# A change to a kernel

A Trainium2 kernel in raw Bass. Each change is traced through the code before it is run; then its result is given, and at the end why.

## The inputs

From the reference program:

~~~python
kernel_name = 'mk_decoder_preln_d1_seqx_r8_ff6b5f'
~~~

The reference program's inputs, by name, type and shape:

~~~text
x: float32 [2, 512, 128]
ctx_768: float32 [2, 154, 96]
L0_attn_w_qkv: float32 [128, 384]
L0_attn_w_proj: float32 [128, 128]
L0_attn_b_proj: float32 [128]
L0_xattn_norm_g: float32 [128]
L0_xattn_norm_b: float32 [128]
L0_xattn_tnorm_g: float32 [96]
L0_xattn_tnorm_b: float32 [96]
L0_xattn_Wq: float32 [128, 128]
L0_xattn_bq: float32 [128]
L0_xattn_Wk: float32 [96, 128]
L0_xattn_bk: float32 [128]
L0_xattn_Wv: float32 [96, 128]
L0_xattn_bv: float32 [128]
L0_ffn_rw1: float32 [128, 512]
L0_ffn_rb1: float32 [512]
L0_ffn_rw2: float32 [512, 8]
L0_ffn_rb2: float32 [8]
L0_ffn_ew1: float32 [8, 128, 512]
L0_ffn_eb1: float32 [8, 512]
L0_ffn_ew2: float32 [8, 512, 128]
L0_ffn_eb2: float32 [8, 128]
~~~

## The kernel

This version passes the check below. Parts that the changes do not touch are left out, as marked.

~~~python
from contextlib import ExitStack
import concourse.bass as bass
import numpy as np
from concourse import mybir
F32 = mybir.dt.float32
F16 = mybir.dt.float16
BF16 = mybir.dt.bfloat16
I32 = mybir.dt.int32
U32 = mybir.dt.uint32
ALU = mybir.AluOpType
ACT = mybir.ActivationFunctionType
AX = mybir.AxisListType
P = 128
B = 2
L = 512
D = 128
H = 16
DH = D // H
TT = L // P
NT = B * TT
HG = 4
G = H // HG
KC = L // P
NC = 154
CD = 96
NCB = NC - P
CW = P + 32
E = 8
F = 512
M = F // P
CAP = 512
EPS = 1e-5
SCALE = float(DH) ** -0.5
NB = 3
NS = 3
NP = 2
LIMIT = 60.0
SHIFT = 64.0
VROWS = 42
def weave(main, filler, per):
    out = []
    for step in main:
        out.append(step)
        for _ in range(per):
            if filler:
                out.append(filler.pop(0))
    return out
def blend(main, filler, rate, start):
    out = []
    due = 0.0
    filler = list(filler)
    for i, step in enumerate(main):
        out.append(step)
        due += rate if i >= start else 0
        while due >= 1 and filler:
            out.append(filler.pop(0))
            due -= 1
    return out + filler
R1, R1S, R2, R2S = 0.45, 0, 1.0, 0
def schedule():
    def attention(b):
        units = [(g, c) for g in range(G) for c in range(KC)]
        out = []
        for i, (g, c) in enumerate(units):
            out.append([("scores1", b, g, c)])
            if i > 0:
                out[-1].append(("values1", b, *units[i - 1]))
            if c == 0 and g > 0:
                out[-1].append(("out1", b, g - 1))
            if c == 1 and g > 0:
                out[-1].append(("heads1", b, g - 1))
        return out + [[("values1", b, *units[-1]), ("out1", b, G - 1)], [("heads1", b, G - 1)]]
    def after_attention(b):
        return [("joined", b), ("project", b), ("norm2", b), ("root", b), ("scale2", b), ("turn2", b),
                ("query2", b), ("sizes", b + B)] + [("spread2", b, g) for g in range(G)] + \
               [("flag", b + B), ("guard", b + B)]
    def cross(b):
        out = []
        for g in range(G + 1):
            if g < G:
                out.append(("scores2", b, g))
            if g > 0:
                out += [("values2", b, g - 1), ("out2", b, g - 1)]
            if g > 1:
                out.append(("heads2", b, g - 2))
        return out + [("heads2", b, G - 1)]
    def router(b):
        return [("norm3", b), ("root", b), ("scale3", b), ("turn3", b)] + [("router_hidden", b, m) for m in range(M)] + \
               [("logits", b), ("places", b), ("gates", b), ("bias_out", b)]
    def experts(b):
        out = []
        for e in range(E):
            out += [("hidden", b, e, m) for m in range(M)]
            if e > 0:
                out.append(("expert_out", b, e - 1))
        return out + [("expert_out", b, E - 1)]
    def flat(groups):
        return [s for g in groups for s in g]
    plan = [("norm1", 0), ("root", 0), ("scale1", 0), ("turn1", 0), ("qkv", 0), ("sizes", 0)] + \
           [("spread1", 0, g) for g in range(G)] + [("flag", 0), ("guard", 0)]
    early = [[("norm1", 1)], [("root", 1)], [("scale1", 1), ("vectors",)], [("turn1", 1), ("ctx_norm",)],
             [("qkv", 1), ("ctx_root",)], [("ctx_scale",)], [("ctx_turn",)], [("ctx_keys",), ("sizes", 1)],
# ... lines 103 to 105 left out
    second = attention(1)
    plan += [("guard", 1)]
    chain = [[s] for s in after_attention(0) + cross(0) + router(0)]
    plan += flat(blend(chain, second, R1, R1S))
    first = experts(0)
    chain = [[s] for s in after_attention(1) + cross(1) + router(1)]
    plan += flat(blend(chain, [[s] for s in first], R2, R2S))
    return plan + experts(1)
BANKS = {
    "vectors": ["vecT"], "turn1": ["xT"], "qkv": ["q", "k", "v"], "spread1": ["sq", "sk"], "sizes": ["size"],
    "flag": ["flag"], "ctx_turn": ["cT"], "ctx_keys": ["k2"], "ctx_spread": ["sk2"],
    "ctx_values": ["v2a", "v2b"],
    "heads1": ["oT"], "joined": ["aT"], "project": ["proj"], "turn2": ["x2T"], "query2": ["q2"], "spread2": ["sq2"],
    "heads2": ["oT2"], "turn3": ["x3T"], "router_hidden": ["r"], "logits": ["lg"],
    "places": ["pos"], "gates": ["gT"], "bias_out": ["b2"], "hidden": ["h"], "expert_out": ["y"],
}
def build(nc, x, ctx_in, w_qkv, w_proj, wq, rw1, rw2, ew1, ew2, eb2, wkv, vectors, rows, c_bias, c_full, c_half,
          out):
    plan = schedule()
    use = {}
    for step in plan:
# ... lines 127 to 139 left out
    for step in plan:
        if step[0] in ("scale1", "scale2", "scale3"):
            normed_tiles += TT
            normed_after[({"scale1": "xT", "scale2": "x2T", "scale3": "x3T"}[step[0]], step[1])] = normed_tiles
# ... lines 144 to 164 left out
    with ExitStack() as stack:
        def sb(name, shape, dt=F32):
            return stack.enter_context(nc.sbuf_tensor(name, shape, dt))
        def sem(name):
            return stack.enter_context(nc.semaphore(name))
        wqkv_s = sb("wqkv_s", [P, 3 * D])
        wproj_s = sb("wproj_s", [P, D])
        wq_s = sb("wq_s", [P, D])
        wkv_s = sb("wkv_s", [CD, 2 * D])
        wk_s, wv_s = wkv_s[:, 0:D], wkv_s[:, D:2 * D]
        rw1_s = sb("rw1_s", [P, F])
        rw2_s = sb("rw2_s", [P, M, E])
        ew1_s = sb("ew1_s", [P, E, F])
        ew2_s = sb("ew2_s", [P, E, M, D])
        eb2_s = sb("eb2_s", [E, D])
        rows_s = sb("rows_s", [P, 2 * D + E])
        bproj_s, bv_s, rb2_s = rows_s[:, 0:D], rows_s[:, D:2 * D], rows_s[:, 2 * D:2 * D + E]
        vec_s = sb("vec_s", [VROWS, P])
        col_s = sb("col_s", [P, VROWS])
        bias_s = sb("bias_s", [P, KC, L])
# ... lines 185 to 193 left out
        xT_s = sb("xT_s", [P, B * L])
# ... lines 195 to 212 left out
        prob_s = sb("prob_s", [P, NP, HG, L])
# ... lines 214 to 219 left out
        x1_s = sb("x1_s", [P, NT, D])
# ... lines 221 to 230 left out
        topf_s = sb("topf_s", [P, NT, 2])
        lg_s = sb("lg_s", [P, NT, E])
        pick_s = sb("pick_s", [P, NT, 2, E])
        picks_s = sb("picks_s", [P, NT, E], F16)
        pr_s = sb("pr_s", [P, NT, 4])
        gate_s = sb("gate_s", [P, NT, E])
        gate2_s = sb("gate2_s", [P, NT, 2, E])
        keep_s = sb("keep_s", [P, NT, E])
        gateT_s = sb("gateT_s", [E, B, L])
        rT_s = prob2_s[:, 0, :, :]
        hT_s = sb("hT_s", [P, 2, M, L])
        bank = [stack.enter_context(nc.psum_tensor(f"bank{i}", [P, 512], F32)) for i in range(NB)]
        sbank = [stack.enter_context(nc.psum_tensor(f"sbank{i}", [P, 512], F32)) for i in range(NS)]
        obank = stack.enter_context(nc.psum_tensor("obank", [P, 512], F32))
        obank2 = stack.enter_context(nc.psum_tensor("obank2", [P, 512], F32))
        in_x = sem("in_x")
        in_first = sem("in_first")
        in_attn = sem("in_attn")
        in_ctx = sem("in_ctx")
        in_cross = sem("in_cross")
        in_router = sem("in_router")
        in_e1 = [sem(f"in_e1_{e}") for e in range(E)]
        in_e2 = [sem(f"in_e2_{e}") for e in range(E)]
        full = [sem(f"bank_full{i}") for i in range(NB)]
        moved = [sem(f"bank_moved{i}") for i in range(NB)]
        s_full = [sem(f"scores_full{i}") for i in range(NS)]
        s_moved = [sem(f"scores_moved{i}") for i in range(NS)]
        hi_done = sem("hi_done")
        biased = sem("biased")
        slot_used = sem("slot_used")
# ... lines 261 to 270 left out
        o_moved = sem("o_moved")
        o2_moved = sem("o2_moved")
# ... lines 273 to 289 left out
        stored = sem("stored")
        def bank_of(key):
            return bank[use[key] % NB]
        def take(pe, key):
            n = use[key]
            if n >= NB:
                pe.wait_ge(moved[n % NB], n // NB)
            return bank[n % NB]
        def filled(key):
            return full[use[key] % NB]
        def wait_full(eng, key):
            n = use[key]
            eng.wait_ge(full[n % NB], n // NB + 1)
            return bank[n % NB]
        def emptied(key):
            return moved[use[key] % NB]
        def wait_moved(eng, key):
            n = use[key]
            eng.wait_ge(moved[n % NB], n // NB + 1)
        def tiles(b):
            return slice(b * TT, (b + 1) * TT)
        def too_large(eng, call):
            wait_moved(eng, ("flag", call))
            return eng.value_load(flag_s[0:1, call:call + 1], min_val=0, max_val=64)
        def operands(call):
            b = call % B
            if call < B:
                return lambda r, g: q16_s[r, b, g, :], lambda r, g: k16_s[r, b, g, :], L
            return lambda r, g: q16_s[r, b, g, :], lambda r, g: k2_s[r, g, b, 0:NC], NC
        block = stack.enter_context(nc.Block())
        @block.sync
        def _(sp):
            sp.dma_start(x_s[:, 0:TT, :], x[0].rearrange("(t p) d -> p t d", p=P)).then_inc(in_x, 16)
            sp.dma_start(wqkv_s[:, :], w_qkv).then_inc(in_first, 16)
            sp.dma_start(half_s[:, :], c_half).then_inc(in_first, 16)
            sp.dma_start(x_s[:, TT:NT, :], x[1].rearrange("(t p) d -> p t d", p=P)).then_inc(in_x, 16)
            sp.dma_start(bias_s[:, :, :], c_bias).then_inc(in_attn, 16)
            sp.dma_start(vec_s[:, :], vectors).then_inc(in_ctx, 16)
            sp.dma_start(ctx_s[:, :, 0, :], ctx_in[:, 0:P, :].rearrange("b k c -> k b c")).then_inc(in_ctx, 16)
            sp.dma_start(ctx_s[0:NCB, :, 1, :], ctx_in[:, P:NC, :].rearrange("b k c -> k b c")).then_inc(in_ctx, 16)
            sp.dma_start(rows_s[:, :], rows.partition_broadcast(P)).then_inc(in_cross, 16)
            sp.dma_start(wkv_s[:, :], wkv).then_inc(in_cross, 16)
            sp.dma_start(wproj_s[:, :], w_proj).then_inc(in_cross, 16)
            sp.dma_start(wq_s[:, :], wq).then_inc(in_cross, 16)
            sp.dma_start(rw1_s[:, :], rw1).then_inc(in_router, 16)
            sp.dma_start(rw2_s[:, :, :], rw2.rearrange("(m p) e -> p m e", p=P)).then_inc(in_router, 16)
            sp.dma_start(eb2_s[:, :], eb2).then_inc(in_router, 16)
            for e in range(E):
                sp.dma_start(ew1_s[:, e, :], ew1[e]).then_inc(in_e1[e], 16)
                sp.dma_start(ew2_s[:, e, :, :], ew2[e].rearrange("(m p) c -> p m c", p=P)).then_inc(in_e2[e], 16)
            def place_keys(n):
                b, g = divmod(n, G)
                wait_moved(sp, ("sk", b, g))
                if n >= 2:
                    last = score_no[(*divmod(n - 2, G), KC - 1, HG - 1)]
                    sp.wait_ge(s_full[last % NS], last // NS + 1)
                for j in range(HG):
                    r = slice(32 * j, 32 * j + 32)
                    sp.dma_start(kz_s[r, n % 2, j, :], k16_s[r, b, g, :]).then_inc(kz_ready[n % 2], 16)
            sp.wait_ge(kz_zero, 1)
            for step in plan:
                if step[0] == "spread1" and step[1:] == (0, 0):
                    place_keys(0)
                if step[0] == "scores1" and step[3] == 0 and step[1:3] != (B - 1, G - 1):
                    place_keys(step[1] * G + step[2] + 1)
                if step[0] == "guard":
                    call = step[1]
                    with sp.If(too_large(sp, call) > 0):
                        sp.wait_ge(halves[call], 2)
                        for part, half in enumerate((maxhi_s, maxlo_s)):
                            for g in range(G):
                                for j in range(HG):
                                    p = 32 * j + 3 * DH + part
                                    sp.dma_start(q16_s[p:p + 1, call % B, g, :],
                                                 half[HG * g + j:HG * g + j + 1, :]).then_inc(shifted[call], 16)
                if step[0] != "expert_out" or step[2] != E - 1:
                    continue
                b = step[1]
                wait_moved(sp, ("y", b, E - 1))
                sp.dma_start(out[b].rearrange("(t p) d -> p t d", p=P), x1_s[:, tiles(b), :]).then_inc(stored, 16)
            sp.wait_ge(stored, 16 * B)
        @block.gpsimd
        def _(pool):
            pool.memset(kz_s[:, :, :, :], 0.0).then_inc(kz_zero, 1)
            pool.memset(ones_s[:, :], 1.0).then_inc(ones_done, 1)
            pool.memset(v_s[:, :, :, :, DH:32], 0.0).then_inc(zeroed, 1)
            pool.memset(v2a_s[:, :, :, DH:32], 0.0).then_inc(zeroed, 1)
            pool.memset(v2b_s[:, :, :, DH:32], 0.0).then_inc(zeroed, 1)
            pool.memset(mv_s[:, NT:NT + 4, :], 1.0).then_inc(pads, 1)
            pool.memset(ctxT4_s[:, :, :, :], 0.0).then_inc(pads, 1)
            pool.memset(ctxT_s[:, :, :], 0.0).then_inc(pads, 1)
            pool.memset(k2hi_s[:, :, :], 0.0).then_inc(pads, 1)
            pool.memset(k2lo_s[:, :, :], 0.0).then_inc(pads, 1)
            pool.wait_ge(zeroed, 3)
            pool.memset(v_s[:, :, :, :, DH:DH + 1], 1.0).then_inc(zeroed, 1)
            pool.memset(v2a_s[:, :, :, DH:DH + 1], 1.0).then_inc(zeroed, 1)
            pool.memset(v2b_s[:, :, :, DH:DH + 1], 1.0).then_inc(zeroed, 1)
            def squares(call):
                b = call % B
                pool.wait_ge(hi_done, hi_after[call])
                pool.tensor_tensor(sq_s[:, call % B, 0, :], qhi_s[:, b, :], qhi_s[:, b, :], ALU.mult).then_inc(squared, 1)
                k, n = (khi_s[:, b, :], L) if call < B else (k2hi_s[:, b, 0:NC], NC)
                pool.tensor_tensor(sq_s[:, call % B, 1, 0:n], k, k, ALU.mult).then_inc(squared, 1)
            squares(0)
            pool.wait_ge(in_x, 32)
            pool.wait_ge(in_cross, 16 * 4)
            def add_bias(b):
                pool.wait_ge(xn_done, normed_after[("xT", b)])
                for t in range(b * TT, (b + 1) * TT):
                    pool.tensor_tensor(x_s[:, t, :], x_s[:, t, :], bproj_s, ALU.add).then_inc(xb_done, 1)
            add_bias(0)
            for step in plan:
                if step == ("turn1", 1):
                    add_bias(1)
                if step[0] == "sizes" and step[1] > 0:
                    squares(step[1])
        @block.scalar
        def _(act):
            act.dma_start(full_s[:, :], c_full).then_inc(in_first, 16)
            act.preload_act_table_set("natural_log_exp_and_others")
            COL = {"eb1": 0, "rb1": E * M, "norm_g": E * M + M, "norm_b": E * M + M + 1,
                   "bq": E * M + M + 2, "bk": E * M + M + 3}
            def column(name, i=0):
                return col_s[:, COL[name] + i:COL[name] + i + 1]
            def move(key, dst, src, func=ACT.Copy, **kw):
                wait_full(act, key)
                act.activation(dst, src, func, **kw).then_inc(emptied(key), 1)
            roots = 0
            def root(ts):
                act.wait_ge(var_done, roots + 1)
                act.activation(rstd_s[:, ts, 1], rstd_s[:, ts, 0], ACT.Ln).then_inc(root_done, 1)
                act.wait_ge(root_done, 2 * roots + 1)
                act.activation(rstd_s[:, ts, 2], rstd_s[:, ts, 1], ACT.Exp, scale=-0.5).then_inc(root_done, 1)
                return roots + 1
            for step in plan:
                stage, arg = step[0], step[1:]
                if stage == "root":
                    roots = root(tiles(*arg))
                elif stage == "ctx_root":
                    roots = root(slice(NT, NT + 4))
                if stage == "vectors":
                    move(("vecT",), col_s[:, 0:VROWS], bank_of(("vecT",))[:, 0:VROWS])
                elif stage == "turn1":
                    b, = arg
                    move(("xT", b), xT_s[:, b * L:(b + 1) * L], bank_of(("xT", b))[:, :])
                elif stage == "qkv":
                    b, = arg
                    for key, hi in (("q", qhi_s), ("k", khi_s)):
                        ps = wait_full(act, (key, b))
                        act.activation(hi[:, b, :], ps[:, :], ACT.Copy).then_inc(hi_done, 1)
                    ps = bank_of(("v", b))
                    act.wait_ge(zeroed, 4)
# ... lines 442 to 445 left out
                elif stage == "ctx_keys":
                    ps = wait_full(act, ("k2",))
                    act.wait_ge(pads, 5)
                    wait_moved(act, ("vecT",))
                    act.activation(k2hi_s[:, :, 0:NC], ps[:, 0:B * CW].rearrange("p (b k) -> p b k", b=B)[:, :, 0:NC],
                                   ACT.Identity, bias=column("bk")).then_inc(hi_done, 1)
                elif stage == "ctx_spread":
                    g, = arg
# ... lines 454 to 457 left out
                elif stage == "scores1":
                    b, g, c = arg
                    slot = slot_no[arg]
                    if slot >= NP:
                        act.wait_ge(slot_used, slot - NP + 1)
                    for j in range(HG):
                        n = score_no[(*arg, j)]
                        act.wait_ge(s_full[n % NS], n // NS + 1)
                        act.activation(prob_s[:, slot % NP, j, :], sbank[n % NS][:, :], ACT.Exp,
                                       scale=SCALE).then_inc(s_moved[n % NS], 1)
                elif stage == "scores2":
                    slot = slot2_no[arg]
# ... lines 470 to 473 left out
                    for j in range(HG + 1):
# ... lines 475 to 477 left out
                        act.activation(dst, sbank[n % NS][:, :], ACT.Exp,
                                       scale=SCALE).then_inc(s_moved[n % NS], 1)
                elif stage == "out1":
                    b, g = arg
                    n = group_no[arg]
                    act.wait_ge(slot_used, slot_no[(b, g, KC - 1)] + 1)
                    if n >= 2:
                        wait_full(act, ("oT", *divmod(n - 2, G)))
                    act.activation(o_s[:, n % 2, :], obank[:, :], ACT.Copy).then_inc(o_moved, 1)
                elif stage == "out2":
                    n = group2_no[arg]
                    act.wait_ge(slot2_used, slot2_no[arg] + 1)
                    if n >= 2:
                        wait_full(act, ("oT2", *divmod(n - 2, G)))
                    act.activation(o2_s[:, n % 2, :], obank2[:, :], ACT.Copy).then_inc(o2_moved, 1)
                elif stage == "joined":
                    b, = arg
                    move(("aT", b), xT_s[:, b * L:(b + 1) * L], bank_of(("aT", b))[:, :])
                elif stage == "query2":
                    b, = arg
                    ps = wait_full(act, ("q2", b))
                    act.activation(qhi_s[:, b, :], ps[:, :], ACT.Identity, bias=column("bq")).then_inc(hi_done, 1)
                elif stage == "spread2":
                    b, g = arg
# ... lines 502 to 509 left out
                    b, = arg
                    act.wait_ge(route_done, b + 1)
                    act.activation(pr_s[:, tiles(b), 1], pr_s[:, tiles(b), 0], ACT.Exp).then_inc(exp_done, 1)
                elif stage == "gates":
                    b, = arg
                    move(("gT", b), gateT_s[:, b, :], bank_of(("gT", b))[0:E, :])
                elif stage == "hidden":
                    b, e, m = arg
                    i = b * E + e
                    if i >= 2 and m == 0:
                        wait_full(act, ("y", (i - 2) // E, (i - 2) % E))
                    move(("h", b, e, m), hT_s[:, i % 2, m, :], bank_of(("h", b, e, m))[:, :], ACT.Relu,
                         bias=column("eb1", e * M + m))
        @block.vector
        def _(dve):
            counts = {"stats": 0, "aggr": 0, "rstd": 0, "root": 0, "hi": 0, "pick": 0, "gate": 0}
            def mean_var(src, rows, where):
                for i, s in enumerate(src):
                    dve.bn_stats(stats_s[0:rows[i], where + i, :], s).then_inc(stats_done, 1)
                counts["stats"] += len(src)
                dve.wait_ge(stats_done, counts["stats"])
                for i in range(len(src)):
                    dve.bn_aggr(mv_s[0:rows[i], where + i, :], stats_s[0:rows[i], where + i, :]).then_inc(aggr_done, 1)
                counts["aggr"] += len(src)
                dve.wait_ge(aggr_done, counts["aggr"])
            def step_rstd(ins):
                ins.then_inc(rstd_done, 1)
                counts["rstd"] += 1
                dve.wait_ge(rstd_done, counts["rstd"])
            def variance(ts, mul, add):
                dve.tensor_scalar(rstd_s[:, ts, 0], mv_s[:, ts, 1], mul, add, ALU.mult, ALU.add).then_inc(var_done, 1)
            def refine(ts):
                counts["root"] += 1
                dve.wait_ge(root_done, 2 * counts["root"])
                r = rstd_s[:, ts, 2]
                step_rstd(dve.tensor_tensor(rstd_s[:, ts, 1], r, r, ALU.mult))
                step_rstd(dve.scalar_tensor_tensor(out=rstd_s[:, ts, 3], in0=rstd_s[:, ts, 1], scalar=-0.5,
                                                   in1=rstd_s[:, ts, 0], op0=ALU.mult, op1=ALU.mult))
                step_rstd(dve.scalar_tensor_tensor(out=r, in0=rstd_s[:, ts, 3], scalar=1.5, in1=r,
                                                   op0=ALU.add, op1=ALU.mult))
            def measure(b, src, mul=1.0, add=EPS):
                ts = tiles(b)
                mean_var([src[:, t, :] for t in range(ts.start, ts.stop)], [P] * TT, ts.start)
                variance(ts, mul, add)
            def normalise(b, src):
                ts = tiles(b)
                refine(ts)
                for t in range(ts.start, ts.stop):
                    dve.tensor_scalar(xn_s[:, t, :], src[:, t, :], mv_s[:, t, 0:1], rstd_s[:, t, 2:3],
                                      ALU.subtract, ALU.mult).then_inc(xn_done, 1)
            def heads(key, kind, den, n, b, g):
                ps = wait_full(dve, (key, b, g))[:, :].rearrange("p (t j r) -> p t j r", t=TT, j=HG)
                dve.reciprocal(rden_s[:, kind, n, :, :], ps[:, :, :, DH]).then_inc(den, 1)
                dve.wait_ge(den, n + 1)
                dst = att_s[:, b, :, g * 32:(g + 1) * 32].rearrange("p t (j d) -> p t j d", j=HG)
                dve.tensor_tensor(dst, ps[:, :, :, 0:DH], rden_s[:, kind, n, :, :].unsqueeze(3).to_broadcast([P, TT, HG, DH]),
                                  ALU.mult).then_inc(emptied((key, b, g)), 1)
            def pick_step(ins):
                ins.then_inc(pick_done, 1)
                counts["pick"] += 1
                dve.wait_ge(pick_done, counts["pick"])
            def gate_step(ins):
                ins.then_inc(gate_done, 1)
                counts["gate"] += 1
                dve.wait_ge(gate_done, counts["gate"])
            for step in plan:
# ... lines 576 to 611 left out
                    dve.tensor_copy(flag_s[0:1, call:call + 1], ps[0:1, 0:1]).then_inc(emptied(("flag", call)), 1)
# ... lines 613 to 712 left out
                elif stage == "query2":
# ... lines 714 to 717 left out
                    dve.scalar_tensor_tensor(out=qlo_s[:, b, :], in0=bank_of(("q2", b))[:, :],
                                             scalar=col_s[:, gc + 2:gc + 3], in1=qhi_s[:, b, :], op0=ALU.add,
                                             op1=ALU.subtract).then_inc(emptied(("q2", b)), 1)
                elif stage == "norm3":
                    b, = arg
                    dve.wait_ge(x2_done, b + 1)
                    measure(b, x1_s)
                elif stage == "logits":
# ... lines 726 to 728 left out
                    dve.tensor_tensor(lg_s[:, ts, :], ps[:, 0:TT * E].rearrange("p (t e) -> p t e", t=TT),
                                      rb2_s.unsqueeze(1).to_broadcast([P, TT, E]), ALU.add).then_inc(emptied(("lg", b)), 1)
                    wait_moved(dve, ("lg", b))
                    for t in range(ts.start, ts.stop):
# ... lines 733 to 737 left out
                    dve.tensor_tensor(pr_s[:, ts, 0], top_s[:, ts, 1], top_s[:, ts, 0],
                                      ALU.subtract).then_inc(route_done, 1)
                    pick_step(dve.tensor_copy(topf_s[:, ts, :], topi_s[:, ts, 0:2]))
                    for k in range(2):
# ... lines 742 to 745 left out
                elif stage == "places":
# ... lines 747 to 755 left out
                    gate_step(ins)
                    gate_step(dve.tensor_tensor(gate2_s[:, ts, 0, :], gate2_s[:, ts, 0, :], gate2_s[:, ts, 1, :], ALU.add))
                    ps = wait_full(dve, ("pos", b))
                    dve.tensor_scalar(keep_s[:, ts, :], ps[:, 0:TT * E].rearrange("p (t e) -> p t e", t=TT), float(CAP),
                                      None, ALU.is_lt).then_inc(emptied(("pos", b)), 1)
                    wait_moved(dve, ("pos", b))
                    gate_step(dve.tensor_tensor(gate_s[:, ts, :], gate2_s[:, ts, 0, :], keep_s[:, ts, :], ALU.mult))
                elif stage == "bias_out":
                    b, = arg
                    ps = wait_full(dve, ("b2", b))
                    dve.tensor_tensor(x1_s[:, tiles(b), :], ps[:, :].rearrange("p (t d) -> p t d", t=TT),
                                      x1_s[:, tiles(b), :], ALU.add).then_inc(emptied(("b2", b)), 1)
                elif stage == "expert_out":
                    b, e = arg
                    wait_moved(dve, ("b2", b) if e == 0 else ("y", b, e - 1))
                    ps = wait_full(dve, ("y", b, e))
                    for t in range(TT):
                        ins = dve.scalar_tensor_tensor(out=x1_s[:, b * TT + t, :], in0=ps[:, t * D:(t + 1) * D],
                                                       scalar=gate_s[:, b * TT + t, e:e + 1], in1=x1_s[:, b * TT + t, :],
                                                       op0=ALU.mult, op1=ALU.add)
                    ins.then_inc(emptied(("y", b, e)), 1)
        @block.tensor
        def _(pe):
            counts = {"xn": 0, "gate": 0, "pick": 0}
            def transposes(key, src, n=TT, rows=P):
                ps = take(pe, key)
                for t in range(n):
                    ins = pe.transpose(ps[0:rows, t * P:(t + 1) * P], src(t), ident_s)
                ins.then_inc(filled(key), 1)
            def normed(key, b):
                pe.wait_ge(xn_done, normed_after[key])
                transposes(key, lambda t: xn_s[:, b * TT + t, :])
            def spread(key, hi, lo, side, g):
                ps = take(pe, key)
                r = slice(32 * g, 32 * g + 32)
                n = hi.free_size()
                pe.matmul(ps[:, 0:n], spread_s[r, 2 * side, :], hi, start=True, stop=False)
                pe.matmul(ps[:, 0:n], spread_s[r, 2 * side + 1, :], lo, start=False, stop=True).then_inc(filled(key), 1)
            def next_scores(n):
                if n >= NS:
                    pe.wait_ge(s_moved[n % NS], n // NS)
                return sbank[n % NS]
            for step in plan:
                stage, arg = step[0], step[1:]
                if stage == "vectors":
                    pe.wait_ge(in_ctx, 16 * 3)
                    ps = take(pe, ("vecT",))
                    n = VROWS
                    pe.transpose(ps[:, 0:n], vec_s[0:n, :], ident_s[0:n, 0:n]).then_inc(filled(("vecT",)), 1)
                elif stage == "turn1":
                    if arg[0] == 0:
                        pe.wait_ge(in_first, 16 * 3)
                    normed(("xT", arg[0]), arg[0])
                elif stage == "qkv":
                    b, = arg
                    wait_moved(pe, ("xT", b))
                    for i, key in enumerate(("q", "k")):
                        ps = take(pe, (key, b))
                        pe.matmul(ps[:, :], wqkv_s[:, i * D:(i + 1) * D], xT_s[:, b * L:(b + 1) * L],
                                  start=True, stop=True).then_inc(filled((key, b)), 1)
                    ps = take(pe, ("v", b))
                    for t in range(TT):
# ... lines 818 to 975 left out
                elif stage == "router_hidden":
                    b, m = arg
                    wait_moved(pe, ("x3T", b))
                    pe.wait_ge(in_router, 16 * 3)
                    ps = take(pe, ("r", b, m))
                    pe.matmul(ps[:, :], rw1_s[:, m * P:(m + 1) * P], xT_s[:, b * L:(b + 1) * L], start=True,
                              stop=True).then_inc(filled(("r", b, m)), 1)
                elif stage == "logits":
                    b, = arg
# ... lines 985 to 987 left out
                    for t in range(TT):
                        for m in range(M):
                            ins = pe.matmul(ps[:, t * E:(t + 1) * E], rT_s[:, m, t * P:(t + 1) * P], rw2_s[:, m, :],
                                            start=(m == 0), stop=(m == M - 1))
                    ins.then_inc(filled(("lg", b)), 1)
                elif stage == "places":
                    b, = arg
# ... lines 995 to 997 left out
                    for t in range(TT):
                        tile = b * TT + t
                        for s in range(tile + 1):
                            ins = pe.matmul(ps[:, t * E:(t + 1) * E], count_s[:, 0 if s == tile else 1, :],
                                            picks_s[:, s, :], start=(s == 0), stop=(s == tile))
                    ins.then_inc(filled(("pos", b)), 1)
                elif stage == "gates":
                    b, = arg
# ... lines 1006 to 1008 left out
                elif stage == "bias_out":
                    b, = arg
                    wait_moved(pe, ("gT", b))
                    ps = take(pe, ("b2", b))
                    for t in range(TT):
                        ins = pe.matmul(ps[:, t * D:(t + 1) * D], gateT_s[:, b, t * P:(t + 1) * P], eb2_s[:, :],
                                        start=True, stop=True)
                    ins.then_inc(filled(("b2", b)), 1)
                elif stage == "hidden":
                    b, e, m = arg
                    if m == 0:
                        pe.wait_ge(in_e1[e], 16)
                    ps = take(pe, ("h", b, e, m))
                    pe.matmul(ps[:, :], ew1_s[:, e, m * P:(m + 1) * P], xT_s[:, b * L:(b + 1) * L], start=True,
                              stop=True).then_inc(filled(("h", b, e, m)), 1)
                elif stage == "expert_out":
                    b, e = arg
                    pe.wait_ge(in_e2[e], 16)
                    for m in range(M):
                        wait_moved(pe, ("h", b, e, m))
                    ps = take(pe, ("y", b, e))
                    for t in range(TT):
                        for m in range(M):
                            ins = pe.matmul(ps[:, t * D:(t + 1) * D], hT_s[:, (b * E + e) % 2, m, t * P:(t + 1) * P],
                                            ew2_s[:, e, m, :], start=(m == 0), stop=(m == M - 1))
                    ins.then_inc(filled(("y", b, e)), 1)
                elif stage == "heads1":
                    n = group_no[arg]
                    pe.wait_ge(o_moved, n + 1)
                    transposes(("oT", *arg), lambda t: o_s[:, n % 2, t * P:(t + 1) * P])
                elif stage == "heads2":
                    n = group2_no[arg]
                    pe.wait_ge(o2_moved, n + 1)
                    transposes(("oT2", *arg), lambda t: o2_s[:, n % 2, t * P:(t + 1) * P])
def constants():
    pos = (np.arange(L, dtype=np.float32) * np.float32((1.0 + np.sqrt(5.0)) / 2.0)) % np.float32(1.0)
    bias = np.exp(-np.abs(pos[:, None] - pos[None, :])) + np.float32(1e-8)
# ... lines 1046 to 1058 left out
    iota = np.tile(np.arange(E, dtype=np.float32), (P, 1))
# ... lines 1060 to 1064 left out
def kernel(x, ctx_768, L0_attn_w_qkv, L0_attn_w_proj, L0_attn_b_proj, L0_xattn_norm_g, L0_xattn_norm_b,
# ... lines 1066 to 1082 left out
    for name, a in given.items():
        a = np.ascontiguousarray(a)
        arrays[name] = a
        args[name] = nc.dram_tensor(name, a.shape, mybir.dt.from_np(a.dtype), kind="ExternalInput").ap()
    out = nc.dram_tensor("out", (B, L, D), F32, kind="ExternalOutput").ap()
# ... lines 1088 to 1091 left out
~~~

## The check

Each version is built for the chip and then run in the instruction-level simulator with its race detector on. The run must end, and the outputs must be finite and agree with the reference within bounds. A version can fail by a data race, a semaphore race, a deadlock, NaN or inf, wrong values, a read of memory that it has not written, or a refusal by the build. The simulator fills memory that was never written with NaN and refuses most reads of bytes that still belong to an earlier tile.

## Change 1, to the kernel above

~~~diff
--- before.py
+++ after.py
@@ -36,6 +36,8 @@
 NP = 2
 LIMIT = 60.0
 SHIFT = 64.0
+WUP = 64.0
+HUP = 4.0
 VROWS = 42
 def weave(main, filler, per):
     out = []
@@ -88,12 +90,15 @@
         return [("norm3", b), ("root", b), ("scale3", b), ("turn3", b)] + [("router_hidden", b, m) for m in range(M)] + \
                [("logits", b), ("places", b), ("gates", b), ("bias_out", b)]
     def experts(b):
-        out = []
-        for e in range(E):
-            out += [("hidden", b, e, m) for m in range(M)]
-            if e > 0:
-                out.append(("expert_out", b, e - 1))
-        return out + [("expert_out", b, E - 1)]
+        hidden = [("hidden", b, *divmod(k, M)) for k in range(E * M)]
+        outs = [("expert_out", b, *divmod(k, TT)) for k in range(E * TT)]
+        out = [("split3", b)]
+        for k in range(E * M + 5):
+            if k < E * M:
+                out.append(hidden[k])
+            if k >= 5:
+                out.append(outs[k - 5])
+        return out
     def flat(groups):
         return [s for g in groups for s in g]
     plan = [("norm1", 0), ("root", 0), ("scale1", 0), ("turn1", 0), ("qkv", 0), ("sizes", 0)] + \
@@ -110,14 +115,19 @@
     first = experts(0)
     chain = [[s] for s in after_attention(1) + cross(1) + router(1)]
     plan += flat(blend(chain, [[s] for s in first], R2, R2S))
-    return plan + experts(1)
+    plan = plan + experts(1)
+    for after, which in ((("guard", 0), (0, 1)), (("scale1", 1), (2,)), (("sizes", 1), (3, 4)),
+                         (("flag", 1), (5, 6, 7))):
+        at = plan.index(after) + 1
+        plan[at:at] = [("weights", e) for e in which]
+    return plan
 BANKS = {
     "vectors": ["vecT"], "turn1": ["xT"], "qkv": ["q", "k", "v"], "spread1": ["sq", "sk"], "sizes": ["size"],
     "flag": ["flag"], "ctx_turn": ["cT"], "ctx_keys": ["k2"], "ctx_spread": ["sk2"],
     "ctx_values": ["v2a", "v2b"],
     "heads1": ["oT"], "joined": ["aT"], "project": ["proj"], "turn2": ["x2T"], "query2": ["q2"], "spread2": ["sq2"],
     "heads2": ["oT2"], "turn3": ["x3T"], "router_hidden": ["r"], "logits": ["lg"],
-    "places": ["pos"], "gates": ["gT"], "bias_out": ["b2"], "hidden": ["h"], "expert_out": ["y"],
+    "places": ["pos"], "gates": ["gT"], "bias_out": ["b2"], "hidden": ["h"],
 }
 def build(nc, x, ctx_in, w_qkv, w_proj, wq, rw1, rw2, ew1, ew2, eb2, wkv, vectors, rows, c_bias, c_full, c_half,
           out):
@@ -174,8 +184,10 @@
         wk_s, wv_s = wkv_s[:, 0:D], wkv_s[:, D:2 * D]
         rw1_s = sb("rw1_s", [P, F])
         rw2_s = sb("rw2_s", [P, M, E])
-        ew1_s = sb("ew1_s", [P, E, F])
-        ew2_s = sb("ew2_s", [P, E, M, D])
+        ew1hi_s = sb("ew1hi_s", [P, E, F], F16)
+        ew1lo_s = sb("ew1lo_s", [P, E, F], F16)
+        ew2hi_s = sb("ew2hi_s", [P, E, F], F16)
+        ew2lo_s = sb("ew2lo_s", [P, E, F], F16)
         eb2_s = sb("eb2_s", [E, D])
         rows_s = sb("rows_s", [P, 2 * D + E])
         bproj_s, bv_s, rb2_s = rows_s[:, 0:D], rows_s[:, D:2 * D], rows_s[:, 2 * D:2 * D + E]
@@ -234,11 +246,18 @@
         picks_s = sb("picks_s", [P, NT, E], F16)
         pr_s = sb("pr_s", [P, NT, 4])
         gate_s = sb("gate_s", [P, NT, E])
+        gatey_s = sb("gatey_s", [P, NT, E])
         gate2_s = sb("gate2_s", [P, NT, 2, E])
         keep_s = sb("keep_s", [P, NT, E])
         gateT_s = sb("gateT_s", [E, B, L])
         rT_s = prob2_s[:, 0, :, :]
-        hT_s = sb("hT_s", [P, 2, M, L])
+        both_s = sb("both_s", [P, 4, M, L], F16)
+        hhi_s, hlo_s = both_s[:, 0:2, :, :], both_s[:, 2:4, :, :]
+        raw_s = both_s[:, 0:4, :, :].rearrange("p s m l -> p (s m l)").bitcast(F32).rearrange("p (s w) -> p s w", w=F)
+        free_s = prob_s[:, :, :, :].rearrange("p s j l -> p (s j) l")
+        h_s = free_s[:, 0:2, :]
+        x3_s = free_s[:, 2:6, :].rearrange("p s l -> p (s l)").bitcast(F16).rearrange("p (b s l) -> p b s l", b=B, s=4)
+        x3hi_s, x3lo_s = x3_s[:, :, 0, :], x3_s[:, :, 1, :]
         bank = [stack.enter_context(nc.psum_tensor(f"bank{i}", [P, 512], F32)) for i in range(NB)]
         sbank = [stack.enter_context(nc.psum_tensor(f"sbank{i}", [P, 512], F32)) for i in range(NS)]
         obank = stack.enter_context(nc.psum_tensor("obank", [P, 512], F32))
@@ -249,8 +268,15 @@
         in_ctx = sem("in_ctx")
         in_cross = sem("in_cross")
         in_router = sem("in_router")
-        in_e1 = [sem(f"in_e1_{e}") for e in range(E)]
-        in_e2 = [sem(f"in_e2_{e}") for e in range(E)]
+        in_raw = [sem(f"in_raw{i}") for i in range(4)]
+        raw_used = sem("raw_used")
+        weights_hi = sem("weights_hi")
+        weights_done = sem("weights_done")
+        x3_hi = sem("x3_hi")
+        x3_split = sem("x3_split")
+        h_split = sem("h_split")
+        y_full = sem("y_full")
+        y_moved = sem("y_moved")
         full = [sem(f"bank_full{i}") for i in range(NB)]
         moved = [sem(f"bank_moved{i}") for i in range(NB)]
         s_full = [sem(f"scores_full{i}") for i in range(NS)]
@@ -306,6 +332,8 @@
         def wait_moved(eng, key):
             n = use[key]
             eng.wait_ge(moved[n % NB], n // NB + 1)
+        def y_bank(b, e):
+            return obank2 if b == 1 and e % 2 == 1 else obank
         def tiles(b):
             return slice(b * TT, (b + 1) * TT)
         def too_large(eng, call):
@@ -334,9 +362,17 @@
             sp.dma_start(rw1_s[:, :], rw1).then_inc(in_router, 16)
             sp.dma_start(rw2_s[:, :, :], rw2.rearrange("(m p) e -> p m e", p=P)).then_inc(in_router, 16)
             sp.dma_start(eb2_s[:, :], eb2).then_inc(in_router, 16)
-            for e in range(E):
-                sp.dma_start(ew1_s[:, e, :], ew1[e]).then_inc(in_e1[e], 16)
-                sp.dma_start(ew2_s[:, e, :, :], ew2[e].rearrange("(m p) c -> p m c", p=P)).then_inc(in_e2[e], 16)
+            def load_weights(k):
+                e, second = divmod(k, 2)
+                if k >= 4:
+                    sp.wait_ge(weights_done, k - 3)
+                if second:
+                    sp.dma_start(raw_s[:, k % 4, :].rearrange("p (m c) -> p m c", m=M),
+                                 ew2[e].rearrange("(m p) c -> p m c", p=P)).then_inc(in_raw[k % 4], 16)
+                else:
+                    sp.dma_start(raw_s[:, k % 4, :], ew1[e]).then_inc(in_raw[k % 4], 16)
+            for k in range(4):
+                load_weights(k)
             def place_keys(n):
                 b, g = divmod(n, G)
                 wait_moved(sp, ("sk", b, g))
@@ -352,6 +388,9 @@
                     place_keys(0)
                 if step[0] == "scores1" and step[3] == 0 and step[1:3] != (B - 1, G - 1):
                     place_keys(step[1] * G + step[2] + 1)
+                if step[0] == "weights" and step[1] + 2 < E:
+                    load_weights(2 * step[1] + 4)
+                    load_weights(2 * step[1] + 5)
                 if step[0] == "guard":
                     call = step[1]
                     with sp.If(too_large(sp, call) > 0):
@@ -362,10 +401,10 @@
                                     p = 32 * j + 3 * DH + part
                                     sp.dma_start(q16_s[p:p + 1, call % B, g, :],
                                                  half[HG * g + j:HG * g + j + 1, :]).then_inc(shifted[call], 16)
-                if step[0] != "expert_out" or step[2] != E - 1:
+                if step[0] != "expert_out" or step[2:] != (E - 1, TT - 1):
                     continue
                 b = step[1]
-                wait_moved(sp, ("y", b, E - 1))
+                sp.wait_ge(y_moved, (b + 1) * E)
                 sp.dma_start(out[b].rearrange("(t p) d -> p t d", p=P), x1_s[:, tiles(b), :]).then_inc(stored, 16)
             sp.wait_ge(stored, 16 * B)
         @block.gpsimd
@@ -397,8 +436,17 @@
                 pool.wait_ge(xn_done, normed_after[("xT", b)])
                 for t in range(b * TT, (b + 1) * TT):
                     pool.tensor_tensor(x_s[:, t, :], x_s[:, t, :], bproj_s, ALU.add).then_inc(xb_done, 1)
+            def weights(e):
+                for k, hi, lo in ((2 * e, ew1hi_s, ew1lo_s), (2 * e + 1, ew2hi_s, ew2lo_s)):
+                    pool.wait_ge(in_raw[k % 4], 16 * (k // 4 + 1))
+                    pool.tensor_scalar(hi[:, e, :], raw_s[:, k % 4, :], WUP, None, ALU.mult).then_inc(weights_hi, 1)
+                    pool.wait_ge(weights_hi, k + 1)
+                    pool.scalar_tensor_tensor(out=lo[:, e, :], in0=raw_s[:, k % 4, :], scalar=WUP, in1=hi[:, e, :],
+                                              op0=ALU.mult, op1=ALU.subtract).then_inc(weights_done, 1)
             add_bias(0)
             for step in plan:
+                if step[0] == "weights":
+                    weights(step[1])
                 if step == ("turn1", 1):
                     add_bias(1)
                 if step[0] == "sizes" and step[1] > 0:
@@ -428,7 +476,9 @@
                 elif stage == "ctx_root":
                     roots = root(slice(NT, NT + 4))
                 if stage == "vectors":
-                    move(("vecT",), col_s[:, 0:VROWS], bank_of(("vecT",))[:, 0:VROWS])
+                    ps = wait_full(act, ("vecT",))
+                    act.activation(col_s[:, 0:E * M], ps[:, 0:E * M], ACT.Copy, scale=HUP)
+                    act.activation(col_s[:, E * M:VROWS], ps[:, E * M:VROWS], ACT.Copy).then_inc(emptied(("vecT",)), 1)
                 elif stage == "turn1":
                     b, = arg
                     move(("xT", b), xT_s[:, b * L:(b + 1) * L], bank_of(("xT", b))[:, :])
@@ -513,13 +563,26 @@
                 elif stage == "gates":
                     b, = arg
                     move(("gT", b), gateT_s[:, b, :], bank_of(("gT", b))[0:E, :])
+                elif stage == "split3":
+                    b, = arg
+                    wait_moved(act, ("x3T", b))
+                    act.wait_ge(slot_used, B * G * KC)
+                    act.activation(x3hi_s[:, b, :], xT_s[:, b * L:(b + 1) * L], ACT.Copy).then_inc(x3_hi, 1)
                 elif stage == "hidden":
                     b, e, m = arg
                     i = b * E + e
-                    if i >= 2 and m == 0:
-                        wait_full(act, ("y", (i - 2) // E, (i - 2) % E))
-                    move(("h", b, e, m), hT_s[:, i % 2, m, :], bank_of(("h", b, e, m))[:, :], ACT.Relu,
-                         bias=column("eb1", e * M + m))
+                    if m == 0:
+                        if i < 2:
+                            act.wait_ge(weights_done, 2 * E)
+                        else:
+                            act.wait_ge(y_full, i - 1)
+                    k = i * M + m
+                    if k >= 2:
+                        act.wait_ge(h_split, k - 1)
+                    ps = wait_full(act, ("h", b, e, m))
+                    kw = dict(bias=column("eb1", e * M + m), scale=HUP / WUP)
+                    act.activation(hhi_s[:, i % 2, m, :], ps[:, :], ACT.Relu, **kw)
+                    act.activation(h_s[:, k % 2, :], ps[:, :], ACT.Relu, **kw).then_inc(emptied(("h", b, e, m)), 1)
         @block.vector
         def _(dve):
             counts = {"stats": 0, "aggr": 0, "rstd": 0, "root": 0, "hi": 0, "pick": 0, "gate": 0}
@@ -759,21 +822,38 @@
                     dve.tensor_scalar(keep_s[:, ts, :], ps[:, 0:TT * E].rearrange("p (t e) -> p t e", t=TT), float(CAP),
                                       None, ALU.is_lt).then_inc(emptied(("pos", b)), 1)
                     wait_moved(dve, ("pos", b))
+                    dve.scalar_tensor_tensor(out=gatey_s[:, ts, :], in0=gate2_s[:, ts, 0, :], scalar=1.0 / (WUP * HUP),
+                                             in1=keep_s[:, ts, :], op0=ALU.mult, op1=ALU.mult)
                     gate_step(dve.tensor_tensor(gate_s[:, ts, :], gate2_s[:, ts, 0, :], keep_s[:, ts, :], ALU.mult))
                 elif stage == "bias_out":
                     b, = arg
                     ps = wait_full(dve, ("b2", b))
                     dve.tensor_tensor(x1_s[:, tiles(b), :], ps[:, :].rearrange("p (t d) -> p t d", t=TT),
                                       x1_s[:, tiles(b), :], ALU.add).then_inc(emptied(("b2", b)), 1)
-                elif stage == "expert_out":
-                    b, e = arg
-                    wait_moved(dve, ("b2", b) if e == 0 else ("y", b, e - 1))
-                    ps = wait_full(dve, ("y", b, e))
+                elif stage == "split3":
+                    b, = arg
+                    dve.wait_ge(x3_hi, b + 1)
+                    dve.tensor_tensor(x3lo_s[:, b, :], xT_s[:, b * L:(b + 1) * L], x3hi_s[:, b, :],
+                                      ALU.subtract).then_inc(x3_split, 1)
+                elif stage == "hidden":
+                    b, e, m = arg
+                    i = b * E + e
+                    wait_moved(dve, ("h", b, e, m))
+                    dve.tensor_tensor(hlo_s[:, i % 2, m, :], h_s[:, (i * M + m) % 2, :], hhi_s[:, i % 2, m, :],
+                                      ALU.subtract).then_inc(h_split, 1)
+                elif stage == "expert_out" and arg[2] == TT - 1:
+                    b, e, t = arg
+                    if e == 0:
+                        wait_moved(dve, ("b2", b))
+                    else:
+                        dve.wait_ge(y_moved, b * E + e)
+                    dve.wait_ge(y_full, b * E + e + 1)
+                    ps = y_bank(b, e)
                     for t in range(TT):
                         ins = dve.scalar_tensor_tensor(out=x1_s[:, b * TT + t, :], in0=ps[:, t * D:(t + 1) * D],
-                                                       scalar=gate_s[:, b * TT + t, e:e + 1], in1=x1_s[:, b * TT + t, :],
-                                                       op0=ALU.mult, op1=ALU.add)
-                    ins.then_inc(emptied(("y", b, e)), 1)
+                                                       scalar=gatey_s[:, b * TT + t, e:e + 1],
+                                                       in1=x1_s[:, b * TT + t, :], op0=ALU.mult, op1=ALU.add)
+                    ins.then_inc(y_moved, 1)
         @block.tensor
         def _(pe):
             counts = {"xn": 0, "gate": 0, "pick": 0}
@@ -1017,21 +1097,35 @@
                 elif stage == "hidden":
                     b, e, m = arg
                     if m == 0:
-                        pe.wait_ge(in_e1[e], 16)
+                        pe.wait_ge(weights_done, 2 * e + 2)
+                        pe.wait_ge(x3_split, b + 1)
                     ps = take(pe, ("h", b, e, m))
-                    pe.matmul(ps[:, :], ew1_s[:, e, m * P:(m + 1) * P], xT_s[:, b * L:(b + 1) * L], start=True,
+                    c = slice(m * P, (m + 1) * P)
+                    pe.matmul(ps[:, :], ew1hi_s[:, e, c], x3hi_s[:, b, :], start=True, stop=False)
+                    pe.matmul(ps[:, :], ew1hi_s[:, e, c], x3lo_s[:, b, :], start=False, stop=False)
+                    pe.matmul(ps[:, :], ew1lo_s[:, e, c], x3hi_s[:, b, :], start=False,
                               stop=True).then_inc(filled(("h", b, e, m)), 1)
                 elif stage == "expert_out":
-                    b, e = arg
-                    pe.wait_ge(in_e2[e], 16)
+                    b, e, t = arg
+                    i = b * E + e
+                    if t == 0:
+                        pe.wait_ge(h_split, (i + 1) * M)
+                        if b == 0 and e == 0:
+                            pe.wait_ge(o_moved, B * G)
+                        elif b == 1 and e == 1:
+                            pe.wait_ge(o2_moved, B * G)
+                        else:
+                            pe.wait_ge(y_moved, i if b == 0 or e == 0 else i - 1)
+                    ps = y_bank(b, e)
+                    r = slice(t * P, (t + 1) * P)
                     for m in range(M):
-                        wait_moved(pe, ("h", b, e, m))
-                    ps = take(pe, ("y", b, e))
-                    for t in range(TT):
-                        for m in range(M):
-                            ins = pe.matmul(ps[:, t * D:(t + 1) * D], hT_s[:, (b * E + e) % 2, m, t * P:(t + 1) * P],
-                                            ew2_s[:, e, m, :], start=(m == 0), stop=(m == M - 1))
-                    ins.then_inc(filled(("y", b, e)), 1)
+                        c = slice(m * D, (m + 1) * D)
+                        pairs = ((hhi_s, ew2hi_s), (hhi_s, ew2lo_s), (hlo_s, ew2hi_s))
+                        for n, (h, w) in enumerate(pairs):
+                            ins = pe.matmul(ps[:, r], h[:, i % 2, m, r], w[:, e, c], start=(m == 0 and n == 0),
+                                            stop=(m == M - 1 and n == 2))
+                    if t == TT - 1:
+                        ins.then_inc(y_full, 1)
                 elif stage == "heads1":
                     n = group_no[arg]
                     pe.wait_ge(o_moved, n + 1)
~~~

### Trace

1. Hunks in order.
- Constants `WUP = 64.0` and `HUP = 4.0`.
- `experts(b)`: `split3`, then 32 `hidden` steps, with 32 per-tile `expert_out` steps trailing by five.
- `schedule`: inserts `("weights", e)` steps. `BANKS` loses `y`.
- SBUF: `ew1_s`/`ew2_s` become four F16 hi/lo tensors; `hT_s` becomes `both_s`, with view `raw_s`; `gatey_s` is added; `h_s`, `x3hi_s`, `x3lo_s` view `prob_s`.
- Semaphores: `in_raw` x4, `raw_used`, `weights_hi`, `weights_done`, `x3_hi`, `x3_split`, `h_split`, `y_full`, `y_moved`; 16 input semaphores leave.
- `y_bank`: `obank` or `obank2`.
- SP: `load_weights` through four slots; the output store waits on `y_moved`.
- Pool: splits the weights. ACT: scaled `vecT` columns, `split3`, two Relu passes. DVE: `gatey_s`, residuals, new accumulation. PE: three fp16 products per block.

2. Views. `both_s` holds 4*4*512 fp16 = 16,384 B per partition, the size of the old `hT_s`. As F32 that is 4096 elements, eight rows of 512; `k % 4` uses rows 0 to 3, 8192 B, exactly `hhi_s`. `prob_s` is eight F32 rows: `h_s` takes rows 0 and 1, and rows 2 to 5 give 4096 fp16 = 2*4*512. `x3` for b=0 lies in row 2 and for b=1 in row 4, so nothing overlaps `h_s`. The weight tensors total 4*8 KiB against 2*16 KiB before; `gatey_s` adds 256 B. Space is settled.

3. Can a raw weight be overwritten early? Load k waits `sp.wait_ge(weights_done, k - 3)`. For k=4 that is 1, so split 0 is done; for k=15 it is 12, so split 11, the previous user of slot 3, is done. Pool waits `16 * (k // 4 + 1)`: 16 for k=0 and 64 for k=15. Each slot has its own semaphore and one load in flight, which meets the Trainium skill's DMA rule of one semaphore per in-flight slot. Between the two Pool instructions stands `pool.wait_ge(weights_hi, k + 1)`, so the residual reads finished bytes.

4. Can SP and Pool block each other? At `weights` e, SP waits for Pool's splits at the same plan position. Pool needs raw slots loaded two experts earlier, plus `squares` and `add_bias` inputs from earlier plan positions. The initial four loads follow SP's loads of the other inputs and need no wait. Expert 7 needs k=14,15, loaded at `weights` 5. No cycle. `plan.index(("flag", 1))` depends partly on left-out lines 103 to 105.

5. Does ACT write `hhi_s` over raw weights? For i=0 and 1, `act.wait_ge(weights_done, 2 * E)` requires 16, every split finished. PE reads expert e's weights after `2 * e + 2`; each hi write precedes its lo write through `weights_hi`. Closed.

6. Who may still read `prob_s` at `split3`? Batch 1's attention is emitted wholly before `experts(0)`, because `blend` returns `out + filler`. ACT waits `slot_used` at 2*4*4 = 32, the last `values1`. ACT's own score writes precede, and the same wait covers them: `values1` waits for DVE's `biased`, which follows DVE's `s_moved` waits. `x3_hi` orders DVE, and `x3_split` orders PE. `wait_moved(act, ("x3T", b))` covers `xT_s`; each batch owns its half, so batch 1's chain does not rewrite batch 0's.

7. Reuse of h. For flat index k, ACT waits `h_split >= k - 1`: k=2 needs 1, k=63 needs 62, meaning residual k-2 is finished. `hhi_s[:, i % 2]` at i=2 needs `y_full >= 1`, y 0 complete; at i=15 it needs 14. PE's `h_split >= (i + 1) * M` covers hi as well: the residual waits `emptied`, attached to the second Relu, behind the first on ACT's strict FIFO queue. The same reasoning covers the split `vecT` copy, whose first part is read only by ACT's later bias use.

8. Does that wait invert the plan? At loop k=4i, `hidden(i,0)` is appended before `outs[4i-5]`, which is `expert_out(i-2, 3)`. ACT therefore waits at `hidden(i,0)` for a later PE step. PE's `hidden(i,0)` does not need ACT's step of the same name, only the bank used three uses earlier, so PE continues. Without interleaving, this closes.

9. Which chain step falls in the gap for batch 0? With rate 1, `chain[j]` precedes `first[j]`. `hidden(i,0)` is first[8i-4] and the matching output first[8i-3], so `chain[8i-3]` intervenes: 13, 21, 29 and 37 for i=2..5. The chain has 14+16+12 = 42 steps; i=6 would need 45. A `scores2` step there would deadlock: five scores through three banks need ACT in the same step. Counting: `scores2` is at 14, 15, 18 and 22. Index 13 is `guard`, 21 `heads2` g=0, 29 `heads2` g=3, 37 `router_hidden` m=3.

10. Test those four. `heads2` at 21 waits for `out2` at 17 and a bank whose last use is h flat 10; the newer ones are 11 and 12. At 29, `out2` is at 27 and the bank's last use is flat 15. At 37, `x3T` belongs to 33 and the bank's last use is flat 19. All are finished by ACT or DVE before their stalled step. PE's part of `guard` is left out; the flag copy itself is at 12, before DVE's stall. The gap causes no cycle in printed code.

11. DVE order: `hidden(i+1,0)` precedes `expert_out(i-1,3)`. The former waits on ACT, which waits `y_full >= i`, given by PE without DVE at that point. DVE then raises `y_moved`, which PE needs for expert i's t=0, later in the plan. No cycle.

12. PSUM. `obank` at b=0,e=0 waits `o_moved >= 8`, the last self-attention read. During batch 0 only `obank` is used while cross-attention holds `obank2`. At b=1: e=0 waits 8; e=1 uses `obank2` after `o2_moved >= 8`; e=2 (i=10) waits 9, the finish of i=8; e=7 (i=15) waits 14, the finish of i=13. Each tile finishes its accumulation before the next tile's `start`; the Trainium skill's PSUM page says `first_mm` clears bits, not data, so finished columns survive. The three products use one group per tile.

13. Values. The first product is 64wx; scale 4/64 with bias 4*eb1 gives 4h. The second is 256y, and `gatey_s` carries 1/256. The bias path keeps unscaled `gate_s`. The omitted lo*lo term is about 2^-22 relative. `gatey_s` is followed by the signalled and waited `gate_s` operation on DVE before use.

14. Operands. Pool touches only SBUF; F16 outputs go only to SBUF; matmuls take fp16 pairs into fp32 PSUM. Pool `scalar_tensor_tensor` is a new form there; the Trainium skill does not say it is excluded, and that remains a residual risk. The store waits `y_moved` 8, then 16, after every tile update.

15. No fault was established. The riskiest access is ACT's reuse of `hhi_s` with its forward wait on `y_full`; `act.wait_ge(y_full, i - 1)` closes the overwrite, and the counted gaps at chain 13, 21, 29 and 37 avoid a cycle. The forecast is a pass, with Pool's new instruction and left-out guard lines as the remaining doubts.

Verdict before the run: it passes the check (chance of passing: 78 in 100).

### Result

The version was refused by the build.

~~~text
ValueError: I-364: Engine Pool is invalid for TensorScalarPtr instruction. Must be DVE. A scalar_tensor_tensor runs only on the Vector engine (DVE), and the compiler refuses the program. Use nc.vector.scalar_tensor_tensor
  line 1182, in kernel: build(nc, out=out, **args)
  line 410, in build: @block.gpsimd
  line 449, in _: weights(step[1])
  line 444, in weights: pool.scalar_tensor_tensor(out=lo[:, e, :], in0=raw_s[:, k % 4, :], scalar=WUP, in1=hi[:, e, :],
~~~

## Trying a fix

Step 14 of the trace found this fault as its residual doubt. The message rejects `pool.scalar_tensor_tensor` at line 444, inside `weights(e)`: that form belongs to DVE only. Every other printed `scalar_tensor_tensor` is already issued through `dve`. Pool needs separate scaling, rounding and subtraction, with waits between them.

~~~diff
--- before.py
+++ after.py
@@ -440,8 +440,10 @@
                 for k, hi, lo in ((2 * e, ew1hi_s, ew1lo_s), (2 * e + 1, ew2hi_s, ew2lo_s)):
                     pool.wait_ge(in_raw[k % 4], 16 * (k // 4 + 1))
-                    pool.tensor_scalar(hi[:, e, :], raw_s[:, k % 4, :], WUP, None, ALU.mult).then_inc(weights_hi, 1)
-                    pool.wait_ge(weights_hi, k + 1)
-                    pool.scalar_tensor_tensor(out=lo[:, e, :], in0=raw_s[:, k % 4, :], scalar=WUP, in1=hi[:, e, :],
-                                              op0=ALU.mult, op1=ALU.subtract).then_inc(weights_done, 1)
+                    raw = raw_s[:, k % 4, :]
+                    pool.tensor_scalar(raw, raw, WUP, None, ALU.mult).then_inc(weights_hi, 1)
+                    pool.wait_ge(weights_hi, 2 * k + 1)
+                    pool.tensor_copy(hi[:, e, :], raw).then_inc(weights_hi, 1)
+                    pool.wait_ge(weights_hi, 2 * k + 2)
+                    pool.tensor_tensor(lo[:, e, :], raw, hi[:, e, :], ALU.subtract).then_inc(weights_done, 1)
             add_bias(0)
             for step in plan:
~~~

Pool now scales the raw slot in place, copies it to fp16 and subtracts, using no `scalar_tensor_tensor`. `weights_hi` rises twice per split, so waits 2k+1 and 2k+2 order all three operations; it ends at 32. `weights_done` still rises once per split, so slot reuse and space are unchanged. Multiplying by 64 is exact for normal values. The remaining risk is that the build stopped before the ACT, DVE and PE blocks, which may hide a second fault. Chance of passing: 77 in 100.

The patched version passed the check.

The run confirms that Pool accepts the three instructions and that the outputs meet the bounds; the patched version was not run on a chip. The patch cures the fault. It keeps the split of the weights on Pool and gives up the unscaled contents of the raw slot, which nothing reads later. The subtraction could instead go to DVE, at the price of waits between the two engines.

## Why change 1 failed

The deciding rule comes from the message: a `scalar_tensor_tensor` runs only on the Vector engine. Buffers, semaphores and values play no part: the message names the engine and the instruction, and the refusal comes before any simulation. Before the change these lines did not exist: the printed Pool block issued only `memset` and `tensor_tensor`, and the expert weights were loaded as fp32 and used by the matmuls without a split.

On a chip. The build refuses this version, so no program exists and nothing reaches a chip.

The trace in hindsight. Step 14 went wrong. It reached the exact instruction, noted that the form was new on Pool, and left it as a residual risk for want of a prohibition. Step 15 then ranked the `hhi_s` reuse above it.

The printed code gave a warning. In the lines shown, every `scalar_tensor_tensor` of the passing kernel is issued by `dve`: in `refine`, `query2` and `expert_out`. Pool issues only `memset` and `tensor_tensor` there. An engine and instruction pair with no printed precedent should have ranked first. That pattern alone does not prove a refusal, since `pool.tensor_scalar` was equally new and builds. Step 3 checked the ordering of the two Pool instructions but not whether Pool accepts the second.

Step 10 also miscounts one bank, which has no bearing on the refusal. In plan order `router_hidden` m=1 at 35, m=2 at 36 and h flat 20 all come between flat 19 and `router_hidden` m=3 at 37. With three banks, the last use of that bank is therefore `router_hidden` m=1, not flat 19. That use also stands before the stalled flat 20 in the plan, so the step's conclusion is not overturned. The patched version keeps the banks, scaling and plan order of the change, and it passed.

To carry over. When a change moves arithmetic to Pool, check each instruction form against the engine before tracing its data: a `scalar_tensor_tensor` must go to the Vector engine, or be split on Pool into simpler forms such as `tensor_scalar` and `tensor_tensor`, with a wait between dependent ones.
